# A change to a kernel

A Trainium2 kernel in raw Bass. Each change is traced through the code before it is run; then its result is given, and at the end why.

## The inputs

From the reference program:

~~~python
kernel_name = 'mk_gnn_resnorm_d2_gnn_r64_11d99d'
~~~

The reference program's inputs, by name, type and shape:

~~~text
x: float32 [50000, 256]
src: int32 [25000]
dst: int32 [25000]
edge_weight: float32 [25000]
node_vec: float32 [50000]
L0_gnn_W_mean: float32 [256, 256]
L0_gnn_b_mean: float32 [256]
L0_gnn_W_ego: float32 [256, 128]
L0_gnn_b_ego: float32 [128]
L0_gnn_W_nb: float32 [256, 128]
L0_gnn_b_nb: float32 [128]
L0_gnn_gate_weight: float32 []
L0_gnn_gate_bias: float32 []
L1_gnn_W1: float32 [4, 256, 256]
L1_gnn_b1: float32 [4, 256]
L1_gnn_W2: float32 [4, 256, 64]
L1_gnn_b2: float32 [4, 64]
L1_gnn_A1: float32 [4, 129, 129]
L1_gnn_ab1: float32 [4, 129]
L1_gnn_A2: float32 [4, 129, 1]
L1_gnn_ab2: float32 [4, 1]
~~~

## The kernel

This version passes the check below. Parts that the changes do not touch are left out, as marked.

~~~python
import numpy as np
import concourse.bass as bass
from concourse import mybir
from contextlib import ExitStack
F32, F32R, F16 = mybir.dt.float32, mybir.dt.float32r, mybir.dt.float16
BF16, I32 = mybir.dt.bfloat16, mybir.dt.int32
ALU, ACT = mybir.AluOpType, mybir.ActivationFunctionType
AX = mybir.AxisListType
P, D = 128, 256
HEADS, HID, FEAT = 4, 256, 64
ATT = 2 * FEAT + 1
EPS = 1e-5
HALF = 5
CHUNK = 4
class Steps:
    def __init__(self, eng, sem):
        self.eng, self.sem, self.base, self.n = eng, sem, 0, 0
    def done(self, ins):
        ins.then_inc(self.sem, 1)
        self.n += 1
    def wait(self, back=0):
# ... lines 22 to 32 left out
def later(j):
    return not isinstance(j, int) or j > 0
def skewed(eng, n, unroll, stages):
    def step(j, q):
        for fn, lag in stages:
            t = j * unroll + (q - lag)
            if not isinstance(t, int) or 0 <= t < n:
# ... lines 40 to 50 left out
def ringed(eng, n, unroll, stages):
    def step(j, q):
        for fn, lag in stages:
            t = j * unroll + (q - lag)
            if not isinstance(t, int) or 0 <= t < n:
# ... lines 56 to 63 left out
def after(t, k):
    return not isinstance(t, int) or t >= k
def row1(ap):
    return ap.unsqueeze(0)
def build(nc, x, src, dst, edge_weight, node_vec, W_mean, b_mean, W_ego, b_ego, W_nb, b_nb, gate_weight,
# ... lines 69 to 74 left out
    ET = EC + 1
# ... lines 76 to 78 left out
    with ExitStack() as ctx:
        def sb(n, s, d=F32):
            return ctx.enter_context(nc.sbuf_tensor(n, s, d))
        def sem(n):
            return ctx.enter_context(nc.semaphore(n))
        part = [ExitStack()]
        def tmp(n, s, d=F32):
            return part[0].enter_context(nc.sbuf_tensor(n, s, d))
        def give_back():
            part[0].close()
            part[0] = ExitStack()
        bank = [ctx.enter_context(nc.psum_tensor(f"bank{i}", [P, 512], F32)) for i in range(8)]
        U = D + P
        MULT = U + D
        hc_tab = nc.dram_tensor("hc_tab", [N + P, 2, U], F32).ap()
# ... lines 94 to 98 left out
        DIG = 256
        ident = sb("ident", [P, P])
# ... lines 101 to 103 left out
        zero_row = sb("zero_row", [P, U])
        NB = 512
        AB = HEADS * ATT
# ... lines 107 to 109 left out
        w_nb = sb("w_nb", [P, 2, 384])
# ... lines 111 to 161 left out
        pool_hop, dve_hop = sem("pool_hop"), sem("dve_hop")
        pc = [0]
        with nc.Block() as block:
            @block.sync
            def _(sp):
# ... lines 167 to 183 left out
                load(w_nb[:, :, 256:384], W_nb.rearrange("(c k) m -> k c m", k=P))
# ... lines 185 to 207 left out
            def _(pool):
                g = nc.gpsimd
                hop = Steps(pool, pool_hop)
# ... lines 211 to 215 left out
                pool.sem_inc(const_ready, 1)
# ... lines 217 to 220 left out
                for t in (ident, below):
                    hop.done(g.memset(t[:, :], 0.0 if t is ident else 1.0))
# ... lines 223 to 225 left out
                hop.done(g.affine_select(out=ident[:, :], in_=ident[:, :], compare_op=ALU.not_equal, fill=1.0,
# ... lines 227 to 230 left out
                pool.sem_inc(const_ready, 1)
            @block.scalar
            def _(act):
                st = Steps(act, act1)
                act.wait_ge(in_sem, loaded)
                st.done(nc.scalar.activation(gates[:, :, 2], nv[:, :], ACT.Sigmoid, bias=gwb[:, 1:2], scale=gwb[:, 0:1]))
                st.wait()
                for k in range(2):
                    st.done(nc.scalar.activation(gates[:, :, k], gates[:, :, 2], ACT.Copy, bias=1.0, scale=-1.0))
                st.done(nc.scalar.activation(w1h[:, :, :], w1f[:, :, :], ACT.Copy))
                rest = N - P * NT
                act.dma_start(hc_tab[P * NT:N, 0, :], zero_row[0:rest, :]).then_inc(c_zeroed, 16)
                act.dma_start(hc_tab[N:N + P, :, :], zero_row[:, :].unsqueeze(1).to_broadcast([P, 2, U]))\
                    .then_inc(c_zeroed, 16)
            @block.vector
            def _(dve):
# ... lines 247 to 265 left out
                st.done(v.tensor_copy(ident16[:, :], ident[:, :]))
                st.done(v.scalar_tensor_tensor(out=earlier_up[:, :], in0=ident[:, :], scalar=float(BASE),
                                               in1=below[:, :], op0=ALU.mult, op1=ALU.add))
                st.done(v.tensor_tensor(rest_down[:, :], rest16[:, :], ident[:, :], ALU.subtract))
                st.wait()
                st.done(v.scalar_tensor_tensor(out=up_back[:, :], in0=ident[:, :], scalar=float(BASE),
                                               in1=below[:, :], op0=ALU.mult, op1=ALU.subtract))
                st.done(v.scalar_tensor_tensor(out=down_back[:, :], in0=ident[:, :], scalar=-float(BASE),
                                               in1=rest_down[:, :], op0=ALU.mult, op1=ALU.subtract))
                st.wait()
                st.done(v.scalar_tensor_tensor(out=rest_down[:, :], in0=ident[:, :], scalar=-float(BASE),
# ... lines 277 to 282 left out
                st.done(v.tensor_copy(w_nb[:, :, 0:256], w_node[:, :, 0:256]))
# ... lines 284 to 287 left out
        TEN = 2 * HALF
        X = [tmp(f"X{s}", [P, HALF, D]) for s in range(2)]
        H = [tmp(f"H{s}", [P, HALF, U]) for s in range(2)]
        O = [tmp(f"O{s}", [P, HALF, D]) for s in range(2)]
        XR = 5
        xT = [tmp(f"xT{b}", [P, D]) for b in range(XR)]
# ... lines 294 to 302 left out
        xt_ready, xt_copied, p_ready = sem("xt_ready"), sem("xt_copied"), sem("p_ready")
# ... lines 304 to 329 left out
        FOLD = P * PAIRS
        oh_ready, oh_used, first_ready, look_b = (sem(n) for n in "oh_ready oh_used first_ready look_b".split())
        pair_ready, look_a, sel_a, sel_b, conv_done, conv_shifted, idx_ready, folded = (sem(n) for n in (
            "pair_ready look_a sel_a sel_b conv_done conv_shifted idx_ready folded").split())
        slot_full = sem("slot_full")
        rec_out = [sem(f"rec_out{b}") for b in range(SR)]
        rec_in = sem("rec_in")
        CHUNKS_IN = [len(range(b, NCH, SR)) for b in range(SR)]
        RS = 12
        SLOTS = [len(range(q, ET, RS)) for q in range(RS)]
        BIG = float(1 << 20)
        ends = tmp("ends", [P, ET])
        in_head = tmp("in_head", [P, ET])
        count = tmp("count", [P, ET])
        all_one = tmp("all_one", [P, ET])
        row_a = tmp("row_a", [P, ET])
        row_b = tmp("row_b", [P, ET])
        own_row = tmp("own_row", [P, 1])
        goes_on = tmp("goes_on", [P, 1])
# ... lines 349 to 355 stand in the diff
        deg_all = tmp("deg_all", [P, 2])
        tab_ready, dve3 = sem("tab_ready"), sem("dve3")
        i_full = sem("i_full")
        xg_in = [sem(f"xg_in{q}") for q in range(RS)]
        cn_out = [sem(f"cn_out{q}") for q in range(RS)]
        acc_ready, turned, turned_out, prod_ready, cn_ready = (sem(n) for n in (
            "acc_ready", "turned", "turned_out", "prod_ready", "cn_ready"))
        first_turned, mask_ready, carry_ready, carry_out, head_in, fix_ready, fix_out = (sem(n) for n in (
            "first_turned", "mask_ready", "carry_ready", "carry_out", "head_in", "fix_ready", "fix_out"))
        LASTR = (ET - 1) % RS
        CNT, FIRST, SORT1, SORT2, TABLES, SUMS, FIX = 0, 83, 85, 189, 291, 293, 378
# ... lines 367 to 372 stand in the diff
        def tiles24(j, i, begin, late=0):
            r, w = run(j, i, begin + late)
            for k in range(AT[w], AT[w + 1] if w + 1 < TEN else 24):
                t = r * 24 + k
                if not isinstance(t, int) or 0 <= t:
                    yield t, k, r
        def pairs(j, i, begin):
            r, w = run(j, i, begin)
            return r * TEN + w, w, r
        def rounds(eng, round_):
            at = 0
            for k, (a, b) in enumerate(LOOPS):
                for j in range(at, a):
                    round_(j, None)
                with eng.Fori(a, b) as j:
                    round_(j, k)
                at = b
            for j in range(at, ITER):
                round_(j, None)
        with nc.Block() as block:
            @block.sync
            def _(sp):
                def load(j, s):
                    if later(j):
                        sp.wait_ge(a_done, j * TEN + (s + 1) * HALF - TEN)
                    sp.dma_start(X[s][:, :, :], x_main[:, bass.ds(j * TEN + s * HALF, HALF), :])\
                        .then_inc(x_in[s], 16)
                def store(j, s):
                    sp.wait_ge(h_done, j * TEN + (s + 1) * HALF)
                    sp.dma_start(h_main[:, bass.ds(j * TEN + s * HALF, HALF), 1, :], H[s][:, :, :])\
                        .then_inc(h_out[s], 16)
                def store_o(j, s):
                    sp.wait_ge(o_done, j * TEN + (s + 1) * HALF)
                    sp.dma_start(o_main[:, bass.ds(j * TEN + s * HALF, HALF), :], O[s][:, :, :])\
                        .then_inc(o_out[s], 16)
                def clear(j):
                    sp.dma_start(c_main[:, bass.ds(j * ZT, ZT), 0, :],
                                 zero_row[:, :].unsqueeze(1).to_broadcast([P, ZT, U])).then_inc(c_zeroed, 16)
                def half(j, s, clears):
                    if not isinstance(j, int) or j < ITER - 1:
                        load(j + 1, s)
                    elif s == 0:
                        sp.wait_ge(a_done, NT - HALF)
                        sp.dma_start(X[0][:, 0, :], x[N - P:N]).then_inc(x_in[0], 16)
# ... lines 417 to 446 left out
            def _(pool):
# ... lines 448 to 450 left out
                def sort_pass(k, source, table):
                    def fill(c, b, n):
                        if k or after(c, SR):
                            pool.wait_ge(rec_out[b], (n + k * CHUNKS_IN[b]) * 64)
                        pool.sem_inc(pool_hop, 1)
                        g.tensor_copy(rec_slot[:, b, :, :].rearrange("p (s t) f -> p s t f", s=2),
                                      source[:, :, :].rearrange("p (s t) f -> p s t f", s=2)[:, :, bass.ds(c * 2, 2), :])\
                            .then_inc(slot_full, 1)
                    def place(c, b, n):
                        pool.wait_ge(slot_full, c + (1 + k * NCH))
                        pool.wait_ge(idx_ready, c + (1 + k * NCH))
                        pool.sem_inc(pool_hop, 1)
                        for q in range(CHUNK):
                            g.indirect_dma_start(out=table,
                                                 out_offset=bass.IndirectOffsetOnAxis(idx1[:, b, q:q + 1], 0),
# ... lines 466 to 469 left out
                sort_pass(0, rec, rec_mid)
                g.dma_start(rec2[:, :, :], rec_mid.rearrange("(p t) f -> p t f", p=P)).then_inc(rec_in, 16)
                pool.wait_ge(rec_in, 16)
                sort_pass(1, rec2, rec_tab)
                flat = rec_tab.rearrange("(p t) f -> p t f", p=P)
                g.dma_start(rec[:, :, :], flat).then_inc(rec_in, 16)
                with nc.allow_non_contiguous_dma(reason="one key for each partition"):
                    g.dma_start(edge_key[0:P - 1, 0:1], flat[1:P, 0, 0:1]).then_inc(rec_in, 16)
                    g.dma_start(edge_key[1:P, 1:2], flat[0:P - 1, ET - 1, 0:1]).then_inc(rec_in, 16)
                pool.wait_ge(c_zeroed, 16 * (NT // ZT + 2))
                pool.wait_ge(tab_ready, 1)
                def index(t, q, n):
                    if q % RS:
                        return
                    many = min(RS, ET - t) if isinstance(t, int) else RS
                    if after(t, 2 * RS):
                        for r in range(RS):
                            pool.wait_ge(cn_out[r], (n * 2 + q // RS - 1) * 16)
# ... lines 488 to 503 stand in the diff
                ringed(pool, ET, 2 * RS, [(put, 10), (index, 0), (fetch, 0)])
                for q in range(RS):
                    pool.wait_ge(cn_out[q], SLOTS[q] * 16)
                g.dma_start(head_c[:, :], hc_tab[N:N + P, 0, :]).then_inc(head_in, 16)
                pool.wait_ge(fix_ready, 1)
                g.indirect_dma_start(out=hc_halves, out_offset=bass.IndirectOffsetOnAxis(fix_i[:, 0:1], 0),
                                     in_=carry_c[:, :], in_offset=None, bounds_check=last_half, oob_is_err=False)\
                    .then_inc(fix_out, 16)
                pool.wait_ge(fix_out, 16)
# ... lines 513 to 523 stand in the diff
                    elif t == 0:
                        act.wait_ge(opened, 1)
                    a.activation(bank[1 + i % 2][:, :], bias_all[:, :], ACT.Copy).then_inc(seeded, 1)
                def select(k, s, w, r):
                    act.wait_ge(look_b, s + (1 + k * PAIRS))
                    if w % 2 == 0 and (k or after(s, TEN)):
                        act.wait_ge(conv_done, (r * SR + w // 2 - SR + 1 + k * NCH) * 2)
                    act.sem_inc(act_hop, 1)
                    q = w % 2 * 2 + 1
                    a.activation(junk[:, 1, w % 2, :], bank[BANKS[w % 2][1]][:, 0:DIG], ACT.Relu,
                                 accum_out=sel[:, w // 2, q:q + 1]).then_inc(sel_b, 1)
                def root(t0, s, n):
                    act.wait_ge(var_ready, t0 + 1)
                    a.activation(sd_s[:, s * HALF:s * HALF + n], var_s[:, s * HALF:s * HALF + n], ACT.Sqrt)\
                        .then_inc(sd_ready, 1)
                def norm(t, half, i):
                    s, k = i // HALF, i % HALF
                    act.wait_ge(nb_ready, half + 1)
                    if after(t, TEN) and k == 0:
                        act.wait_ge(o_out[s], (half - s) * 8)
                    a.activation(O[s][:, k, :], H[s][:, k, 0:D], ACT.Identity, bias=nb_s[:, i:i + 1],
# ... lines 545 to 553 stand in the diff
                        act.wait_ge(cn_out[q], n * 16)
                    a.activation(cn[q][:, :], bank[PRODS[q % 3]][:, 0:U], ACT.Copy, scale=row_b[:, bass.ds(t, 1)])\
                        .then_inc(cn_ready, 1)
# ... lines 557 to 564 stand in the diff
                        if part == 1 + k or now is not None and begin <= now < begin + PAIRS:
# ... lines 566 to 572 stand in the diff
                        a.activation(carry[:, :], bank[4][:, 0:D], ACT.Copy).then_inc(carry_out, 1)
                    if now == FIX + 3:
                        act.wait_ge(turned, ET + 1)
                        a.activation(accT[0][:, :], bank[5][:, 0:D], ACT.Copy).then_inc(turned_out, 1)
                def round_(j, part):
                    for i in range(TEN):
# ... lines 579 to 585 stand in the diff
                            if i < HALF - 1:
                                norm(t - (TEN - 1), j * 2 - 2, i + 1)
                            elif i < TEN - 1:
                                norm(t - (TEN - 1), j * 2 - 1, i + 1)
                        if i == 7:
                            root(j * 2, 0, HALF)
                        if i == TEN - 1:
                            norm(j * TEN, j * 2, 0)
                        side(j, i, part)
                copy_x(0, 0)
                copy_x(1, 1)
                seed(0, 0)
                rounds(act, round_)
                root(ITER * 2 - 1, 1, HALF)
                for k in range(1, TEN):
                    norm(NT - TEN + k, ITER * 2 - 2 + k // HALF, k)
                root(ITER * 2, 0, 1)
                norm(NT, ITER * 2, 0)
            @block.vector
            def _(dve):
                v = nc.vector
                st = Steps(dve, dve3)
                def first(t, i):
                    s, k = i // HALF, i % HALF
                    dve.wait_ge(p_ready, t + 1)
                    if after(t, TEN):
                        dve.wait_ge(o_done, t - (TEN - 1))
                        if k == 0:
                            dve.wait_ge(h_out[s], (t - i) // TEN * 16 if isinstance(t, int) else hround[0] * 16)
                    if k == 0:
                        many = HALF if not isinstance(t, int) or t < NT else 1
                        v.tensor_copy(H[s][:, 0:many, D:D + 3], gates[:, bass.ds(t, many), :])
                    v.scalar_tensor_tensor(out=H[s][:, k, 0:D], in0=bank[1 + i % 2][:, 0:D],
                                           scalar=gates[:, bass.ds(t, 1), 1], in1=X[s][:, k, :], op0=ALU.mult,
                                           op1=ALU.add).then_inc(a_done, 1)
                def add(t, i):
                    s, k = i // HALF, i % HALF
                    dve.wait_ge(a_done, t + 1)
                    v.scalar_tensor_tensor(out=H[s][:, k, 0:D], in0=bank[1 + i % 2][:, D:2 * D],
                                           scalar=gates[:, bass.ds(t, 1), 2], in1=H[s][:, k, 0:D], op0=ALU.mult,
# ... lines 626 to 630 left out
                def variances(t_end, half, s, n):
                    dve.wait_ge(s_done, t_end)
                    dve.sem_inc(dve_hop, 1)
                    for k in range(n):
                        ins = v.bn_aggr(mv[:, s * HALF + k, :], stats[:, s * HALF + k, :])
                    ins.then_inc(mv_done, 1)
# ... lines 637 to 646 left out
                def count_tile(t, q):
                    if after(t, 8):
                        dve.wait_ge(oh_used, t - 7)
                    for d in range(2):
                        ins = v.tensor_scalar(oh[:, q, d * DIG:(d + 1) * DIG], iota_d[:, :],
                                              dig[:, d, bass.ds(t, 1)], None, ALU.is_equal)
                    ins.then_inc(oh_ready, 1)
                def first_places():
# ... lines 655 to 668 left out
                    dve.sem_inc(first_ready, 1)
# ... lines 670 to 677 left out
                def pair_digits(k, s, w):
                    if k or after(s, TEN):
                        dve.wait_ge(look_b, s - 5 + k * PAIRS)
                    for h in range(2):
                        ins = v.tensor_scalar(oh[:, w, h * DIG:(h + 1) * DIG], iota_d[:, :],
                                              dig[:, k, bass.ds(s + (w % 2 * (PAIRS - 1) + h), 1)], None, ALU.is_equal)
                    ins.then_inc(pair_ready, 1)
                def select(k, s, w):
                    dve.wait_ge(look_a, s + (1 + k * PAIRS))
                    dve.sem_inc(dve_hop, 1)
                    q = w % 2 * 2
                    v.scalar_tensor_tensor(out=junk[:, 0, w % 2, :], in0=iota_d[:, :],
                                           scalar=dig[:, k, bass.ds(s + w % 2 * (PAIRS - 1), 1)],
# ... lines 691 to 693 left out
                def convert(k, c, b, n):
                    dve.wait_ge(sel_a, c * 2 + (2 + k * PAIRS))
                    dve.wait_ge(sel_b, c * 2 + (2 + k * PAIRS))
                    dve.sem_inc(dve_hop, 1)
# ... lines 698 to 718 left out
                    else:
                        v.tensor_copy(idx1[:, b, :], sel[:, b, :]).then_inc(idx_ready, 1)
                        dve.sem_inc(conv_done, 2)
                LEAD, LAG = 2, 1
                def sort_step(k, begin, j, i, part):
                    now = j * TEN + i if isinstance(j, int) else None
# ... lines 725 to 727 left out
                    if part == 1 + k or now is not None and begin + LAG <= now < begin + LAG + PAIRS:
# ... lines 729 to 731 left out
                    if part == 1 + k or now is not None and begin <= now < begin - LEAD + PAIRS:
                        s, w, r = pairs(j, i, begin - LEAD)
                        pair_digits(k, s, w)
                    if part == 1 + k or now is not None and begin <= now < begin + PAIRS:
# ... lines 736 to 738 left out
                def tables():
                    dve.wait_ge(rec_in, 64)
                    st.done(v.memset(all_one[:, :], 1.0))
                    st.done(v.memset(acc[RS - 1][:, :], 0.0))
# ... lines 743 to 760 left out
                    st.done(v.tensor_reduce(head_n[:, 0:1], in_head[:, :], AX.X, ALU.add))
                    st.done(v.reciprocal(row_b[:, :], count[:, :]))
                    st.wait()
                    st.done(v.tensor_reduce(head_n[:, 1:2], head_end[:, :], AX.X, ALU.add))
                    st.done(v.tensor_scalar(count[:, :], row_b[:, :], -1.0, 1.0, ALU.mult, ALU.add))
# ... lines 766 to 768 left out
                    st.done(v.tensor_tensor(row_b[:, :], row_b[:, :], count[:, :], ALU.add))
# ... lines 770 to 785 left out
                    dve.sem_inc(tab_ready, 1)
                def shares():
# ... lines 788 to 790 left out
                    dve.sem_inc(tab_ready, 1)
                def fix_rows():
# ... lines 793 to 802 left out
                    dve.sem_inc(mask_ready, 1)
# ... lines 804 to 812 left out
                def fix_sum():
                    dve.wait_ge(head_in, 16)
                    dve.wait_ge(prod_ready, ET + 1)
                    st.done(v.tensor_tensor(head_c[:, :], bank[6][:, 0:U], head_c[:, :], ALU.add))
                    st.wait()
                    v.tensor_scalar(carry_c[:, :], head_c[:, :], deg_all[:, 1:2], None, ALU.mult).then_inc(fix_ready, 1)
                def run_sum(t, q, n):
                    dve.wait_ge(xg_in[q], n * 16 + 16)
                    if after(t, RS):
                        dve.wait_ge(turned, t - (RS - 1))
                    if after(t, 1):
                        dve.wait_ge(acc_ready, t)
                    v.scalar_tensor_tensor(out=acc[q][:, :], in0=acc[(q - 1) % RS][:, :],
                                           scalar=same[:, bass.ds(t, 1)], in1=xg[q][:, :], op0=ALU.mult,
                                           op1=ALU.add).then_inc(acc_ready, 1)
                def side(j, i, part):
                    now = j * TEN + i if isinstance(j, int) else None
                    if part == 0 or now is not None and now < FIRST:
                        for t, k, r in tiles24(j, i, CNT):
                            if not isinstance(t, int) or t < ET:
# ... lines 833 to 837 left out
                    for k, begin in enumerate((SORT1, SORT2)):
                        sort_step(k, begin, j, i, part)
# ... lines 840 to 843 left out
                    if part == 3 or now is not None and SUMS <= now:
                        for t, k, r in tiles24(j, i, SUMS):
                            if not isinstance(t, int) or t < ET:
                                run_sum(t, k % RS, r * 2 + k // RS)
# ... lines 848 to 850 left out
                for s in range(2):
                    v.memset(H[s][:, :, D + 3:U], 0.0)
                def round_(j, part):
                    hround[0] = j
                    for i in range(TEN):
# ... lines 856 to 859 left out
                        elif i:
                            stat(j * TEN + (i - 1), i - 1)
                        add(j * TEN + i, i)
                        if i == 2 and later(j):
                            scales(j * 2 - 1, 1, HALF)
                        if i == 5:
                            variances(j * TEN + HALF, j * 2, 0, HALF)
                        if i == 7:
                            scales(j * 2, 0, HALF)
                        side(j, i, part)
                rounds(dve, round_)
                stat(NT - 1, TEN - 1)
                variances(NT, ITER * 2 - 1, 1, HALF)
                scales(ITER * 2 - 1, 1, HALF)
                hround[0] = ITER
                first(NT, 0)
                add(NT, 0)
                stat(NT, 0)
                variances(NT + 1, ITER * 2, 0, 1)
                scales(ITER * 2, 0, 1)
# ... lines 880 to 893 stand in the diff
                    p = bank[1 + i % 2]
                    pe.wait_ge(xt_copied, t + 1)
                    for c in range(2):
                        ins = t_.matmul(p[:, 0:384], xT[i % XR][:, c * P:(c + 1) * P], w_node[:, c, :], start=False,
                                        stop=c == 1, skip_group_check=True)
                    ins.then_inc(p_ready, 1)
                def count_tile(t, q):
                    pe.wait_ge(oh_ready, t + 1)
                    t_.matmul(bank[5][:, :], ones16[:, :], oh[:, q, :], start=isinstance(t, int) and t == 0,
                              stop=isinstance(t, int) and t == ET - 1, skip_group_check=True).then_inc(oh_used, 1)
                def start_places(k):
                    pe.wait_ge(first_ready, 1)
                    if k:
                        pe.wait_ge(sel_a, PAIRS)
                        pe.wait_ge(sel_b, PAIRS)
                    for pair, places in zip(BANKS, ((first_at, first_low), (scan, hist))):
                        for b, place in zip(pair, places):
                            t_.matmul(bank[b][:, 0:DIG], ident[:, :], place[:, k * DIG:(k + 1) * DIG], start=True,
                                      stop=False, skip_group_check=True)
                def joined(h, w, weight, of):
                    return t_.matmul(bank[BANKS[w % 2][h]][:, 0:DIG], weight[:, :],
# ... lines 915 to 920 left out
                    joined(0, w, ones, 1)
                    pe.wait_ge(sel_b, s + (1 + k * PAIRS))
                    joined(1, w, down, 1)
                    joined(1, w, ident_, 1)
                def look(k, s, w):
                    earlier, rest_, ones, ident_, up, down = STREAMS[w % 2]
                    pe.wait_ge(pair_ready, s + (1 + k * PAIRS))
                    joined(0, w, earlier, 0).then_inc(look_a, 1)
                    joined(1, w, up, 1)
                    joined(1, w, ones, 0).then_inc(look_b, 1)
                def sort_step(k, s, w, r):
                    if isinstance(s, int) and s == 0:
                        start_places(k)
                    elif after(s, 2):
                        rest(k, s - 2, (w - 2) % TEN)
                    look(k, s, w)
                def turn_sum(t, q):
                    pe.wait_ge(acc_ready, t + 1)
                    if after(t, 2):
                        pe.wait_ge(turned_out, t - 1)
                    for c in range(2):
                        ins = t_.transpose(bank[TURNS[q % 2]][:, c * P:(c + 1) * P], acc[q][:, c * P:(c + 1) * P],
                                           ident[:, :])
                    ins.then_inc(turned, 1)
                def product_sum(t, q):
                    pe.wait_ge(turned_out, t + 1)
# ... lines 947 to 960 stand in the diff
                              skip_group_check=True)
                    t_.matmul(bank[4][:, D:D + 1], earlier_same[:, :], count[:, ET - 1:ET], start=False, stop=True,
                              skip_group_check=True).then_inc(carry_ready, 1)
                def turn_carry():
                    pe.wait_ge(carry_out, 1)
                    for c in range(2):
                        ins = t_.transpose(bank[5][:, c * P:(c + 1) * P], carry[:, c * P:(c + 1) * P], ident[:, :])
                    ins.then_inc(turned, 1)
                def product_carry():
                    pe.wait_ge(turned_out, ET + 1)
                    for c in range(2):
                        ins = t_.matmul(bank[6][:, 0:384], accT[0][:, c * P:(c + 1) * P], w_nb[:, c, :],
                                        start=c == 0, stop=c == 1)
                    ins.then_inc(prod_ready, 1)
                def side(j, i, part):
                    now = j * TEN + i if isinstance(j, int) else None
                    if part == 0 or now is not None and 1 <= now < FIRST:
                        for t, k, r in tiles24(j, i, CNT, 1):
                            if not isinstance(t, int) or t < ET:
                                count_tile(t, k % 8)
                    for k, begin in enumerate((SORT1, SORT2)):
                        if part == 1 + k or now is not None and begin <= now < begin + PAIRS:
# ... lines 983 to 989 stand in the diff
                        t_.transpose(bank[5][:, 0:P], rec[:, 0, 0:1].to_broadcast([P, P]), ident[:, :])\
                            .then_inc(first_turned, 1)
                    if now is not None and now - FIX in (1, 2, 4):
                        {1: carries, 2: turn_carry, 4: product_carry}[now - FIX]()
                def round_(j, part):
                    for i in range(TEN):
# ... lines 996 to 1002 stand in the diff
                ins.then_inc(opened, 1)
                turn(0, 0, 0)
                turn(1, 1, 0)
                rounds(pe, round_)
                product(NT, 0)
        give_back()
        US = ET // 2
        u_idx = tmp("u_idx", [P, 2, 2, 4], I32)
        u_hc = [tmp(f"u_hc{s}", [P, 4, 2 * U]) for s in range(2)]
        u_h = [tmp(f"u_h{s}", [P, 4, D]) for s in range(2)]
        u_x = [tmp(f"u_x{s}", [P, 4, D]) for s in range(2)]
        u_st = tmp("u_st", [P, 4, 6])
        u_mv = [tmp(f"u_mv{s}", [P, 4, 2]) for s in range(2)]
        u_var = tmp("u_var", [P, 4])
        u_sd = tmp("u_sd", [P, 4])
        u_r = tmp("u_r", [P, 4])
        u_nb = tmp("u_nb", [P, 4])
        xh = [tmp(f"xh{s}", [P, 2, 512], F32R) for s in range(2)]
# ... lines 1021 to 1037 left out
        with nc.Block() as block:
            @block.gpsimd
            def _(pool):
                g = nc.gpsimd
                def fetch(u, s):
# ... lines 1043 to 1045 left out
                    pool.sem_inc(pool_hop, 1)
                    g.tensor_copy(u_idx[:, s, :, :], idx_s[:, bass.ds(u * 2, 2), :]).then_inc(u_full, 1)
                    pool.wait_ge(u_full, u + 1)
                    pool.sem_inc(pool_hop, 1)
                    for b in range(2):
                        g.indirect_dma_start(out=u_hc[s][:, b, :], out_offset=None, in_=hc_rows,
                                             in_offset=bass.IndirectOffsetOnAxis(u_idx[:, s, b, 1:2], 0))\
                            .then_inc(u_in[s], 16)
                        g.indirect_dma_start(out=u_hc[s][:, 2 + b, :], out_offset=None, in_=hc_rows,
                                             in_offset=bass.IndirectOffsetOnAxis(u_idx[:, s, b, 0:1], 0))\
                            .then_inc(u_in[s], 16)
                def gate(u, s):
                    pool.wait_ge(u_in[s], (u - s) * 32 + 64)
                    pool.sem_inc(pool_hop, 1)
                    for k in range(4):
                        c = u_hc[s][:, k, 0:U].rearrange("p (t d) -> p t d", t=3)
                        g.tensor_tensor(c, c, u_hc[s][:, k, MULT:MULT + 3].unsqueeze(2).to_broadcast([P, 3, P]),
                                        ALU.mult).then_inc(u_scaled, 1)
                    for h in range(2):
                        pool.wait_ge(u_scaled, u * 4 + (2 * h + 2))
                        pool.sem_inc(pool_hop, 1)
                        sl = slice(2 * h, 2 * h + 2)
                        g.tensor_tensor(u_hc[s][:, sl, P:D], u_hc[s][:, sl, P:D], u_hc[s][:, sl, D:U], ALU.add)\
# ... lines 1069 to 1071 left out
            def _(sp):
                def keep_x(u, s):
                    sp.wait_ge(v_x, u * 4 + 4)
                    sp.dma_start(edge_tab[bass.ds(u * 2, 2), :, 0:D].rearrange("b p d -> p b d"),
                                 u_x[s][:, 0:2, :]).then_inc(x_out[s], 16)
                def keep_f(u, s):
                    sp.wait_ge(f_ready, u * 2 + 2)
                    sp.dma_start(edge_tab[bass.ds(u * 2, 2), :, D:2 * D].rearrange("b p d -> p b d"),
# ... lines 1080 to 1085 left out
            def _(act):
# ... lines 1087 to 1090 left out
                def norm(u, s):
# ... lines 1092 to 1095 left out
                    for k in range(4):
                        a.activation(u_x[s][:, k, :], u_h[s][:, k, :], ACT.Identity, bias=u_nb[:, k:k + 1],
                                     scale=u_r[:, k:k + 1]).then_inc(v_x, 1)
                def high(u, s):
# ... lines 1100 to 1102 left out
                    for c in range(2):
                        a.activation(xh[s][:, c, :], bank[c][:, :], ACT.Copy).then_inc(t_high, 1)
# ... lines 1105 to 1117 left out
                def seed(u, b):
                    if isinstance(u, int) and u + b == 0:
# ... lines 1120 to 1122 left out
                    for k in range(2):
                        o = k * (AB // 2)
                        a.activation(bank[6 + k][:, 0:AB // 2], ab1b[:, o:o + AB // 2], ACT.Copy).then_inc(s_seeded, 1)
# ... lines 1126 to 1144 left out
            def _(dve):
                v = nc.vector
                def stat(u, s):
# ... lines 1148 to 1150 left out
                    dve.sem_inc(dve_hop, 1)
                    v.tensor_tensor(u_h[s][:, :, :], u_hc[s][:, :, U:U + D], u_hc[s][:, :, 0:D], ALU.add)\
# ... lines 1153 to 1157 left out
                    dve.sem_inc(dve_hop, 1)
# ... lines 1159 to 1162 left out
                def scale(u, s):
# ... lines 1164 to 1179 left out
                def turn_feat(u, s, part):
                    dve.wait_ge(cat_ready, u * 4 + 4)
                    if after(u, 2) and part == 0:
                        dve.wait_ge(f_out[s], (u - s) * 8)
                    at = FEAT + 32 * part
                    for e in range(4):
                        ins = v.transpose(feat[s][e * 32:(e + 1) * 32, :, :]
# ... lines 1187 to 1189 left out
                    ins.then_inc(f_ready, 1)
                def dots(u, s, b):
# ... lines 1192 to 1194 left out
                    for k in range(2):
                        o = k * (AB // 2)
                        v.scalar_tensor_tensor(out=att[:, o:o + AB // 2], in0=a1e[:, o:o + AB // 2],
                                               scalar=rec[:, bass.ds(u * 2 + b, 1), 2], in1=bank[6 + k][:, 0:AB // 2],
# ... lines 1199 to 1205 left out
                    if b:
                        dve.wait_ge(dots_done, u * 8 + 8)
                        v.tensor_copy(score[:, bass.ds(u * 2, 2), :], d_slot[:, :, :]).then_inc(sc_done, 1)
# ... lines 1209 to 1224 left out
                skewed(dve, US, 2, [(stat, 0), (relu_1, 2), (feat_0, 3), (scale, 0), (relu_3, 2), (dots_0, 3),
                                    (relu_5, 2), (low, 1), (dots_1, 3), (feat_1, 3), (relu_7, 2)])
            @block.tensor
            def _(pe):
                t_ = nc.tensor
                def turn(u, s):
                    pe.wait_ge(v_x, u * 4 + 4)
                    if after(u, 1):
                        pe.wait_ge(t_low, u * 2)
                    for c in range(2):
                        for k in range(4):
                            ins = t_.transpose(bank[c][:, k * P:(k + 1) * P], u_x[s][:, k, c * P:(c + 1) * P],
                                               ident[:, :])
                    ins.then_inc(t_ready, 1)
                def hidden(u, s, m):
# ... lines 1240 to 1244 left out
                    for w, xx in ((w1h, xh), (w1l, xh), (w1h, xl)):
                        for c in range(2):
                            ins = t_.matmul(bank[2 + m % 2][:, :], w[:, c, m * P:(m + 1) * P], xx[s][:, c, :],
                                            start=n == 0, stop=n == 5)
                            n += 1
                    ins.then_inc(w1_ready, 1)
                def features(u, k):
# ... lines 1252 to 1255 left out
                    for h in range(2):
                        for c in range(2):
                            m = 2 * (2 * k + h) + c
                            for side in range(2):
                                ins = t_.matmul(bank[4 + k][side * FEAT:(side + 1) * FEAT, h * 2 * P:(h + 1) * 2 * P],
                                                w2f[:, m, :], hidT[m][:, side * 2 * P:(side + 1) * 2 * P],
                                                start=c == 0, stop=c == 1, skip_group_check=True)
                    ins.then_inc(w2_ready, 1)
                def scores(u, s, b):
                    pe.wait_ge(cat_ready, u * 4 + 4)
                    pe.wait_ge(s_seeded, u * 4 + 2 * b + 2)
                    for k in range(2):
                        for h in range(2):
                            ins = t_.matmul(bank[6 + k][:, h * ATT:(h + 1) * ATT], catT[s][:, k, h, b, :],
                                            a1f[:, 2 * k + h, :], start=False, stop=True, skip_group_check=True)
                    ins.then_inc(a_ready, 1)
# ... lines 1272 to 1294 left out
                for k in range(2):
                    ins = t_.matmul(bank[6 + k][:, 0:AB // 2], ident[:, :], ab1b[:, 0:AB // 2], start=True, stop=True)
                ins.then_inc(opened_s, 1)
                skewed(pe, US, 2, [(hidden_0, 1), (features_1, 2), (hidden_1, 1), (hidden_2, 1), (scores_0, 2),
                                   (hidden_3_4, 1), (turn, 0), (hidden_5, 1), (scores_1, 2), (hidden_6, 1),
# ... lines 1300 to 1337 left out
        IN0 = [len(range(q, ET, RS)) * 16 for q in range(SL)]
        pair_rows = edge_tab.rearrange("b p d -> (b p) d")
        with nc.Block() as block:
            @block.sync
            def _(sp):
                def load(t, q):
# ... lines 1344 to 1346 left out
                    sp.dma_start(er[q][:, :], edge_tab[bass.ds(t, 1)].rearrange("b p d -> (b p) d"))\
# ... lines 1348 to 1350 left out
            def _(pool):
# ... lines 1352 to 1354 left out
                g.partition_all_reduce(mxa[:, :], mx[:, :], P, bass.bass_isa.ReduceOp.max).then_inc(mxa_ready, 1)
                pool.wait_ge(at_ready, 1)
                g.indirect_dma_start(out=fix_e[:, :], out_offset=None, in_=pair_rows,
                                     in_offset=bass.IndirectOffsetOnAxis(fix_at[:, :], 0)).then_inc(fix_x_in, 16)
                pool.wait_ge(den_ready, 1)
                def weigh(t, at):
# ... lines 1361 to 1364 left out
                    pool.sem_inc(pool_hop, 1)
                    g.tensor_tensor(val[q][:, :].rearrange("p (h f) -> p h f", h=HEADS),
                                    er[q][:, D:2 * D].rearrange("p (h f) -> p h f", h=HEADS),
                                    wgt[:, bass.ds(t, 1), :].rearrange("p o h -> p (o h)").unsqueeze(2)
                                    .to_broadcast([P, HEADS, FEAT]), ALU.mult).then_inc(val_ready, 1)
                def index(t, q):
                    if q % SL:
                        return
                    many = min(SL, ET - t) if isinstance(t, int) else SL
# ... lines 1374 to 1376 left out
                    pool.sem_inc(pool_hop, 1)
                    g.tensor_copy(e_idx[:, q:q + many, :], idx_s[:, bass.ds(t, many), :]).then_inc(i5_full, many)
                def put(t, q):
                    pool.wait_ge(zo_ready, t + 1)
                    pool.wait_ge(i5_full, t + 1)
                    pool.sem_inc(pool_hop, 1)
                    g.indirect_dma_start(out=out, out_offset=bass.IndirectOffsetOnAxis(e_idx[:, q, 3:4], 0),
# ... lines 1384 to 1387 left out
                g.indirect_dma_start(out=out, out_offset=bass.IndirectOffsetOnAxis(fix_i[:, 1:2], 0),
# ... lines 1389 to 1394 left out
            def _(act):
# ... lines 1396 to 1398 left out
                def choose(t, q):
                    if after(t, 2):
                        act.wait_ge(head_used, t - 1)
                    a.activation(pick[q % 2][:, :], ident[:, :], ACT.Copy, scale=head_end[:, bass.ds(t, 1)])\
# ... lines 1403 to 1408 left out
                def norm(t, q):
# ... lines 1410 to 1413 left out
                    a.activation(zo[q][:, :], z[q][:, :], ACT.Identity, bias=z_b[:, q:q + 1],
                                 scale=z_r[:, q:q + 1]).then_inc(zo_ready, 1)
# ... lines 1416 to 1419 left out
                a.activation(fix_o[:, :], fix_z[:, :], ACT.Identity, bias=fix_s[:, 3:4], scale=fix_s[:, 2:3])\
                    .then_inc(fo_ready, 1)
            @block.vector
            def _(dve):
# ... lines 1424 to 1437 left out
                dve.sem_inc(at_ready, 1)
# ... lines 1439 to 1441 left out
                v.tensor_reduce(mx[:, :], raw[:, :, :].rearrange("p t h -> p h t"), AX.X, ALU.max)\
                    .then_inc(mx_ready, 1)
                dve.wait_ge(mxa_ready, 1)
                for h in range(HEADS):
                    ins = v.tensor_scalar(raw[:, :, h], raw[:, :, h], mxa[:, h:h + 1], 0.0, ALU.subtract, ALU.min)
                ins.then_inc(sub_done, 1)
# ... lines 1448 to 1458 left out
                st.done(v.tensor_reduce(fix_w[:, 0, :], w_end[:, :, :], AX.X, ALU.add))
# ... lines 1460 to 1468 left out
                def add(t, q):
# ... lines 1470 to 1475 left out
                    v.scalar_tensor_tensor(out=agg[q][:, :], in0=agg[(q - 1) % SL][:, :],
                                           scalar=same[:, bass.ds(t, 1)], in1=val[q][:, :], op0=ALU.mult,
# ... lines 1478 to 1486 left out
                def aggr(t, q):
                    dve.wait_ge(zst, t + 1)
                    dve.sem_inc(dve_hop, 1)
# ... lines 1490 to 1495 left out
                def scale(t, q):
# ... lines 1497 to 1508 left out
                skewed(dve, ET, SL, [(aggr, 4), (add, 1), (scale, 6), (join, 2), (shift, 6), (stat, 3),
# ... lines 1510 to 1543 left out
            def _(pe):
                t_ = nc.tensor
                def heads(t, q):
                    pe.wait_ge(pick_ready, t + 1)
                    pe.wait_ge(agg_ready, t + 1)
                    t_.matmul(bank[0][:, 0:D], pick[q % 2][:, :], agg[q][:, :], start=not after(t, 1),
                              stop=isinstance(t, int) and t == ET - 1,
# ... lines 1551 to 1553 left out
                t_.matmul(bank[2][:, 0:D], earlier_same[:, :], tail[:, :], start=True, stop=True)
                t_.matmul(bank[1][:, 0:HEADS], earlier_same[:, :], w_sum[:, ET - 1, :], start=True, stop=True)\
# ... lines 1556 to 1578 left out
~~~

## The check

Each version is built for the chip and then run in the instruction-level simulator with its race detector on. The run must end, and the outputs must be finite and agree with the reference within bounds. A version can fail by a data race, a semaphore race, a deadlock, NaN or inf, wrong values, a read of memory that it has not written, or a refusal by the build. The simulator fills memory that was never written with NaN and refuses most reads of bytes that still belong to an earlier tile.

## Change 1, to the kernel above

~~~diff
--- before.py
+++ after.py
@@ -349,7 +349,7 @@
         xg = [tmp(f"xg{q}", [P, D]) for q in range(RS)]
         acc = [tmp(f"acc{q}", [P, D]) for q in range(RS)]
         cn = [tmp(f"cn{q}", [P, U]) for q in range(RS)]
-        accT = [tmp(f"accT{b}", [P, D]) for b in range(2)]
+        accT = [tmp(f"accT{b}", [P, D]) for b in range(4)]
         carry = tmp("carry", [P, D])
         head_c = tmp("head_c", [P, U])
         carry_c = tmp("carry_c", [P, U])
@@ -367,6 +367,9 @@
         AT = [0, 2, 4, 7, 9, 12, 14, 16, 19, 21]
         TURNS, PRODS = (3, 4), (5, 6, 7)
         LOOPS = ((2, 8), (10, 18), (20, 28), (30, 37))
+        def turn_bank(t, i, part):
+            alone = t >= SUMS - 3 if isinstance(t, int) else part == 3
+            return 0 if alone or i % 2 == 0 else 3
         def run(j, i, begin):
             w = i - begin % TEN
             return j - begin // TEN + w // TEN, w % TEN
@@ -488,16 +491,19 @@
                     pool.sem_inc(pool_hop, 1)
                     g.tensor_copy(e_idx[:, q:q + many, :], idx_s[:, bass.ds(t, many), :]).then_inc(i_full, many)
                 def fetch(t, q, n):
-                    pool.wait_ge(i_full, t + 1)
-                    if after(t, RS):
-                        pool.wait_ge(acc_ready, t - (RS - 1))
-                    pool.sem_inc(pool_hop, 1)
+                    if q % 2 == 0:
+                        if q % RS == 0:
+                            pool.wait_ge(i_full, t + 1)
+                        if after(t, RS):
+                            pool.wait_ge(acc_ready, t - (RS - 2))
+                        pool.sem_inc(pool_hop, 1)
                     g.indirect_dma_start(out=xg[q % RS][:, :], out_offset=None, in_=x,
                                          in_offset=bass.IndirectOffsetOnAxis(e_idx[:, q, 0:1], 0))\
                         .then_inc(xg_in[q % RS], 16)
                 def put(t, q, n):
-                    pool.wait_ge(cn_ready, t + 1)
-                    pool.sem_inc(pool_hop, 1)
+                    if q % 2 == 0:
+                        pool.wait_ge(cn_ready, t + 2)
+                        pool.sem_inc(pool_hop, 1)
                     g.indirect_dma_start(out=hc_halves, out_offset=bass.IndirectOffsetOnAxis(e_idx[:, q, 2:3], 0),
                                          in_=cn[q % RS][:, :], in_offset=None, bounds_check=last_half, oob_is_err=False)\
                         .then_inc(cn_out[q % RS], 16)
@@ -513,11 +519,11 @@
             @block.scalar
             def _(act):
                 a = nc.scalar
-                def copy_x(t, i):
+                def copy_x(t, i, part=None):
                     act.wait_ge(xt_ready, t + 1)
                     if after(t, XR):
                         act.wait_ge(p_ready, t - (XR - 1))
-                    a.activation(xT[i % XR][:, :], bank[0][:, 0:D], ACT.Copy).then_inc(xt_copied, 1)
+                    a.activation(xT[i % XR][:, :], bank[turn_bank(t, i, part)][:, 0:D], ACT.Copy).then_inc(xt_copied, 1)
                 def seed(t, i):
                     if after(t, 2):
                         act.wait_ge(h_done, t - 1)
@@ -545,9 +551,9 @@
                                  scale=r_s[:, i:i + 1]).then_inc(o_done, 1)
                 def copy_sum(t, q):
                     act.wait_ge(turned, t + 1)
-                    if after(t, 2):
-                        act.wait_ge(prod_ready, t - 1)
-                    a.activation(accT[q % 2][:, :], bank[TURNS[q % 2]][:, 0:D], ACT.Copy).then_inc(turned_out, 1)
+                    if after(t, 4):
+                        act.wait_ge(prod_ready, t - 3)
+                    a.activation(accT[q % 4][:, :], bank[TURNS[q % 2]][:, 0:D], ACT.Copy).then_inc(turned_out, 1)
                 def main_part(t, q, n):
                     act.wait_ge(prod_ready, t + 1)
                     if after(t, RS):
@@ -557,8 +563,8 @@
                 def sums(t, k, r):
                     if not isinstance(t, int) or t < ET:
                         copy_sum(t, k % RS)
-                    if not isinstance(t, int) or 1 <= t <= ET:
-                        main_part(t - 1, (k - 1) % RS, r * 2 + (k - 1) // RS)
+                    if not isinstance(t, int) or 3 <= t <= ET + 2:
+                        main_part(t - 3, (k - 3) % RS, r * 2 + (k - 3) // RS)
                 def side(j, i, part):
                     now = j * TEN + i if isinstance(j, int) else None
                     for k, begin in enumerate((SORT1, SORT2)):
@@ -566,7 +572,7 @@
                             select(k, *pairs(j, i, begin))
                     if part == 3 or now is not None and SUMS < now:
                         for t, k, r in tiles24(j, i, SUMS, 1):
-                            if not isinstance(t, int) or t <= ET:
+                            if not isinstance(t, int) or t <= ET + 2:
                                 sums(t, k, r)
                     if now == FIX + 1:
                         act.wait_ge(carry_ready, 1)
@@ -579,7 +585,7 @@
                         t = j * TEN + i
                         seed(t + 1, (i + 1) % TEN)
                         if not isinstance(t, int) or t + 2 <= NT:
-                            copy_x(t + 2, (i + 2) % TEN)
+                            copy_x(t + 2, (i + 2) % TEN, part)
                         if later(j):
                             if i == 2:
                                 root(j * 2 - 1, 1, HALF)
@@ -880,14 +886,17 @@
             @block.tensor
             def _(pe):
                 t_ = nc.tensor
-                def turn(t, i, jx):
+                def turn(t, i, jx, part=None):
                     s, k = i // HALF, i % HALF
                     if k == 0:
                         pe.wait_ge(x_in[s], jx * 16 + 16)
-                    if after(t, 1):
+                    b = turn_bank(t, i, part)
+                    if b == turn_bank(t - 1, (i - 1) % TEN, part):
                         pe.wait_ge(xt_copied, t)
+                    elif after(t, 2):
+                        pe.wait_ge(xt_copied, t - 1)
                     for c in range(2):
-                        ins = t_.transpose(bank[0][:, c * P:(c + 1) * P], X[s][:, k, c * P:(c + 1) * P], ident[:, :])
+                        ins = t_.transpose(bank[b][:, c * P:(c + 1) * P], X[s][:, k, c * P:(c + 1) * P], ident[:, :])
                     ins.then_inc(xt_ready, 1)
                 def product(t, i):
                     pe.wait_ge(seeded, t + 1)
@@ -947,14 +956,14 @@
                     if after(t, 3):
                         pe.wait_ge(cn_ready, t - 2)
                     for c in range(2):
-                        ins = t_.matmul(bank[PRODS[q % 3]][:, 0:U], accT[q % 2][:, c * P:(c + 1) * P], w_nb[:, c, :],
+                        ins = t_.matmul(bank[PRODS[q % 3]][:, 0:U], accT[q % 4][:, c * P:(c + 1) * P], w_nb[:, c, :],
                                         start=c == 0, stop=c == 1)
                     ins.then_inc(prod_ready, 1)
                 def sums(t, k, r):
                     if not isinstance(t, int) or t < ET:
                         turn_sum(t, k % RS)
-                    if not isinstance(t, int) or 1 <= t <= ET:
-                        product_sum(t - 1, (k - 1) % RS)
+                    if not isinstance(t, int) or 2 <= t <= ET + 1:
+                        product_sum(t - 2, (k - 2) % RS)
                 def carries():
                     pe.wait_ge(mask_ready, 1)
                     t_.matmul(bank[4][:, 0:D], earlier_same[:, :], acc[LASTR][:, :], start=True, stop=True,
@@ -983,7 +992,7 @@
                             sort_step(k, *pairs(j, i, begin))
                     if part == 3 or now is not None and SUMS < now:
                         for t, k, r in tiles24(j, i, SUMS, 1):
-                            if not isinstance(t, int) or t <= ET:
+                            if not isinstance(t, int) or t <= ET + 2:
                                 sums(t, k, r)
                     if now == FIX:
                         pe.wait_ge(cn_ready, ET)
@@ -996,7 +1005,7 @@
                         t = j * TEN + i
                         product(t, i)
                         if not isinstance(t, int) or t + 2 <= NT:
-                            turn(t + 2, (i + 2) % TEN, j + (i + 2) // TEN)
+                            turn(t + 2, (i + 2) % TEN, j + (i + 2) // TEN, part)
                         side(j, i, part)
                 for b in range(2):
                     ins = t_.matmul(bank[1 + b][:, 0:384], ident[:, :], w_node[:, b, :], start=True, stop=True)
~~~

### Trace

1. Hunks in order.
- accT: 2 → 4 buffers, +2 KiB per partition.
- `turn_bank`: new, picks bank 0 or 3.
- Pool `fetch`/`put`: waits and hops only on even q; acc_ready and cn_ready targets change.
- `copy_x`: reads `bank[turn_bank(...)]`.
- `copy_sum`: accT[q % 4], waits prod_ready t - 3.
- ACT `sums`: `main_part` lags by 3, bound ET + 2.
- `turn`: new bank and new xt_copied waits.
- PE `sums`: `product_sum` reads accT[q % 4] and lags by 2, bound ET + 1.
- Both callers pass `part`.

2. Do PE and ACT choose the same bank for one tile? Both call `turn_bank(t, i, part)` with t+2 and (i+2)%10. Since t = 10j + i, the parity of i is the parity of t. Preamble: tile 0 bank 0, tile 1 bank 3. Loop parts 0 to 2 end at j=27, tile at most 281, alternating. Static j=28,29: tiles 282 to 287 alternate, 288 to 301 have t >= 288 and use bank 0. Part 3 (j=30..36) starts at tile 302, `alone` true. Static j≥37 is also alone. The two engines agree on every tile.

3. Is a transpose bank overwritten before its copy? Tile 0: b=0, `turn_bank(-1, 9)` is 3, so no wait; bank 0 is fresh. Tile 1: 3 against 0, `after(1,2)` false, no wait; bank 3 is fresh. Tile 2 waits xt_copied 1, so tile 0's copy is done. Tile 100 waits 99, so tile 98 (same bank) is copied. Tile 288: bank 0, predecessor 287 in bank 3, waits 287, so tile 286 is copied. Tile 289: equal banks, waits 289, so 288 is copied. Every predecessor in the same bank is covered.

4. Does bank 3 collide with TURNS? The first `turn_sum(0)` writes bank 3 at now=292. PE issued turn(289), which waited xt_copied 289, at now=287, so tile 287 was already read by ACT. PE goes through its waits in order, hence bank 3 is free by then. Count uses bank 5. The sort uses `BANKS`, whose definition is left out; whether it names bank 3 between now=85 and 291 cannot be read. The printed lines show no such use. This stays an open risk: a collision there would be a PSUM bank conflict or spoiled sort sums.

5. Is xT still protected? `copy_x` keeps p_ready t-4 for five slots. PE could now be one turn further ahead of ACT, but product(t) precedes turn(t+2) and waits xt_copied t+1, which is exactly the new target. xt_ready waits are ge on one PE-ordered source.

6. `fetch`: slot t%12, unroll 24, so q and t share parity. For even t≥12 the wait is acc_ready t-10. t=12 waits 2: run_sum(0) and run_sum(1) are done, freeing slots 0 and 1 for fetches 12 and 13. t=100 waits 90, covering run_sum(88) and (89). Odd fetches inherit the earlier Pool wait.
The i_full wait is only at q = 0 and 12. `index` fills all 12 columns in one `tensor_copy` and increments by `many` on completion, so i_full ≥ t+1 implies the whole batch. `indirect_dma_start` on odd q has no new wait and thus needs no fresh hop; `place` likewise issues several after one.

7. `put`: even t waits cn_ready t+2, covering both t and t+1. Could ET be odd, making the last wait ET+1 against a total of ET? `fill` rearranges the record source as "p (s t) f" with s=2, which needs an even tile count, and the next block handles tiles as US = ET//2 pairs. Taking PAIRS as near 102 from SORT2 and SUMS, ET is about 204. The last even put is ET-2 and waits ET, which is reached.

8. accT. copy_sum(t) writes slot t%4, last read by product(t-4). Wait prod_ready t-3 means products 0..t-4 are done. t=4 waits 1. product_sum(t) waits turned_out t+1 and reads t%4. Matching.

9. Cycle test between PE and ACT at tile t. PE turn_sum(t) needs turned_out t-1, copy_sum(t-2). product_sum(t-2) needs turned_out t-1 and cn_ready t-4, main_part(t-5), issued in ACT sums(t-2). ACT copy_sum(t) needs turned t+1; main_part(t-3) needs prod_ready t-2, product_sum(t-3), issued in PE sums(t-1). All point backwards. First trips: PE sums(2) is product 0; ACT sums(3) is main_part 0. PRODS bank of product p was last read by main_part(p-3), and cn_ready p-2 covers it.

10. With Pool: at Pool step T (even), put(T-10) needs cn_ready T-8, main_part(T-9), which ACT issues after copy_sum(T-6). That needs run_sum(T-6) and fetch(T-6), issued before step T. main_part(t) needs put(t-12), issued at Pool step t-2, which needs cn_ready at most t-10, thus main_part(t-11). fetch and index in between wait on older items: index(24) wants cn_out 16 for slots 0..11, puts already issued. No cycle. xg_in and cn_out never have two increments in flight per slot, as reuse follows a wait on the earlier one.

11. Indices of main_part at k<3: k=0, t=24r: q = (-3)%12 = 9, n = 2r-1, and (24r-3)//12 = 2r-1. Correct. In part 3, j=30, i=0 gives r=0, k=19,20, so t-3 ≥ 16 and the unconditional `after` waits are valid (n=1). The loop ends at j=36, t = 188, below ET.

12. Tail, with ET=204. t=205 (r=8, k=13) falls at now 377: PE product_sum(203). t=206 (k=14=AT[6]) falls at now 378 = FIX: ACT main_part(203). PE at FIX waits cn_ready 204. Does ACT reach that point without PE passing its own side(378)? ACT needs turn(380) and h_done 378; PE issues product(378) and turn(380) before side. DVE's work there depends on products already issued. So cn_ready reaches 204. Bank 5 is then free for the `first_turned` transpose, bank 4 for `carries` (turned_out 204 already seen), and accT[0], last read by product 200, is rewritten only after turned ET+1. product_carry still waits turned_out ET+1 = 205, which copy_sum's 204 plus one gives.

13. Legality and space: fp32 transposes into bank 3, 256 columns, one bank; ACT reads PSUM, allowed. The total of SBUF cannot be formed; growth is 2 KiB.

14. Weighing: every printed dependence closes. The riskiest new access is the transpose into bank 3. Against the sums phase it is closed by `return 0 if alone ...` with turn(289)'s wait; against the sort it rests on the left-out `BANKS`. The forecast is a pass, with a bank conflict in the sort as the main remaining doubt.

Verdict before the run: it passes the check (chance of passing: 80 in 100).

### Result

The version passed the check. It also gave the right result on a Trainium2 chip.

## Why change 1 passed

A near version failed with a data race:

~~~text
PsumBankConflict: PSUM bank conflict (core 0): Activation READ(bank0) and the earlier PE WRITE(bank0) both use PSUM bank 0, partitions 0-31, and nothing orders them: the earlier instruction is PE instruction #6 and engine Activation is only synchronized with PE instructions through #4.
Prior Instruction I-7759 :  PE Matmult out=[dt.float32@bank0_set+384:[[512, 128], [1, 128]]] in=[dt.float32@ident_set:[[128, 128], [1, 128]], dt.float32@X0_set+384:[[1280, 128], [1, 128]]] start_tensor_calc=True stop_tensor_calc=True is_transpose=True tile_size=(128, 128) tile_position=(0, 0)  update:S[xt_ready]++1
[cut]
~~~

From that version to this one (the hunks that bear on the fault; 2 others are left out):

~~~diff
--- before.py
+++ after.py
@@ -366,6 +366,9 @@
         CNT, FIRST, SORT1, SORT2, TABLES, SUMS, FIX = 0, 83, 85, 189, 291, 293, 378
         AT = [0, 2, 4, 7, 9, 12, 14, 16, 19, 21]
-        PRODS = (4, 5, 6, 7)
+        TURNS, PRODS = (3, 4), (5, 6, 7)
         LOOPS = ((2, 8), (10, 18), (20, 28), (30, 37))
+        def turn_bank(t, i, part):
+            alone = t >= SUMS - 3 if isinstance(t, int) else part == 3
+            return 0 if alone or i % 2 == 0 else 3
         def run(j, i, begin):
             w = i - begin % TEN
@@ -517,9 +520,9 @@
             def _(act):
                 a = nc.scalar
-                def copy_x(t, i):
+                def copy_x(t, i, part=None):
                     act.wait_ge(xt_ready, t + 1)
                     if after(t, XR):
                         act.wait_ge(p_ready, t - (XR - 1))
-                    a.activation(xT[i % XR][:, :], bank[0][:, i % 2 * D:(i % 2 + 1) * D], ACT.Copy).then_inc(xt_copied, 1)
+                    a.activation(xT[i % XR][:, :], bank[turn_bank(t, i, part)][:, 0:D], ACT.Copy).then_inc(xt_copied, 1)
                 def seed(t, i):
                     if after(t, 2):
@@ -584,5 +586,5 @@
                         seed(t + 1, (i + 1) % TEN)
                         if not isinstance(t, int) or t + 2 <= NT:
-                            copy_x(t + 2, (i + 2) % TEN)
+                            copy_x(t + 2, (i + 2) % TEN, part)
                         if later(j):
                             if i == 2:
@@ -885,13 +887,15 @@
             def _(pe):
                 t_ = nc.tensor
-                def turn(t, i, jx):
+                def turn(t, i, jx, part=None):
                     s, k = i // HALF, i % HALF
                     if k == 0:
                         pe.wait_ge(x_in[s], jx * 16 + 16)
-                    if after(t, 2):
+                    b = turn_bank(t, i, part)
+                    if b == turn_bank(t - 1, (i - 1) % TEN, part):
+                        pe.wait_ge(xt_copied, t)
+                    elif after(t, 2):
                         pe.wait_ge(xt_copied, t - 1)
                     for c in range(2):
-                        o = i % 2 * D + c * P
-                        ins = t_.transpose(bank[0][:, o:o + P], X[s][:, k, c * P:(c + 1) * P], ident[:, :])
+                        ins = t_.transpose(bank[b][:, c * P:(c + 1) * P], X[s][:, k, c * P:(c + 1) * P], ident[:, :])
                     ins.then_inc(xt_ready, 1)
                 def product(t, i):
@@ -1002,5 +1006,5 @@
                         product(t, i)
                         if not isinstance(t, int) or t + 2 <= NT:
-                            turn(t + 2, (i + 2) % TEN, j + (i + 2) // TEN)
+                            turn(t + 2, (i + 2) % TEN, j + (i + 2) // TEN, part)
                         side(j, i, part)
                 for b in range(2):
~~~

The easiest break is a transpose for one tile writing a bank that ACT is still reading for its predecessor. While banks alternate, `elif after(t, 2)` with `xt_copied, t - 1` orders it after the copy two tiles back, the last user of that bank. Where both tiles share a bank, `if b == turn_bank(t - 1, ...)` demands `xt_copied, t`.

Both engines use the same switch, `t >= SUMS - 3`, which is 290. Tile 289 is the last in bank 3. Tile 291 waits for `xt_copied` 291, so bank 3 is free before `turn_sum(0)` at now = 294.

The near version put both tiles in halves of bank 0 and kept only `t - 1`. In its message the output `bank0_set+384` and the input `X0_set+384` are tile 1, c = 1. Likely PE #1 and #2 are the opening matmuls, #3 and #4 tile 0, #5 and #6 tile 1. ACT's first `copy_x`, likely the reader, waited for `xt_ready` 1, hence #4. Disjoint columns do not help: the PSUM page states that two engines on one bank and quadrant collide, and the message applies that rule. Its `turn_sum` lines are left out, so whether they shared one bank in the same way cannot be read here.

The trace in hindsight. The forecast was right; step 3's same-bank rule decided it.
- Step 2: "288 to 301 have t >= 288"; the threshold is 290.
- Step 3: "Tile 289: equal banks, waits 289"; it uses bank 3 and waits 288.
- Step 4: "now=292"; it is 294. "turn(289), which waited xt_copied 289"; 288. Tile 289 itself uses bank 3, so that wait does not free the bank, here or in step 14; `turn(291)`'s wait does.
- Step 11: "k=19,20"; 14 and 15, so t-3 starts at 11 with n=0. "t = 188"; 181.
- Step 12: "now 377" for t=205 is 379; "now 378" for t=206 is 380.

With the guessed ET=204, PE would wait at FIX for `cn_ready` 204 before issuing the last products and hang, so the guess in steps 7 and 12 fails. ET is at most 201: at now = 378 ACT has issued `main_part` only up to 200, and its next `copy_x` needs `turn(381)`, which PE issues after FIX. The pass settles the `BANKS` doubt. Step 10 rested partly on the left-out body of `ringed`.

To carry over. When a PSUM transpose ring gains a second buffer and its wait is loosened by one tile, check that consecutive tiles use different banks, not halves of one, and recheck the wait at the tile where alternation stops.
